# A change to a kernel

A Trainium2 kernel in raw Bass. Each change is traced through the code before it is run; then its result is given, and at the end why.

## The inputs

The reference program's inputs, by name, type and shape:

~~~text
L0_attn_x: float32 [8, 512, 128]
L0_attn_W_in: float32 [128, 1056]
L0_attn_A_log: float32 [32]
L0_attn_dt_bias: float32 [32]
L0_attn_B_norm_bias: float32 [1, 64]
L0_attn_C_norm_bias: float32 [1, 64]
L0_attn_W_out: float32 [256, 128]
L0_ffn_W_r: float32 [128, 128]
L0_ffn_W_k: float32 [128, 128]
L0_ffn_W_v: float32 [128, 128]
L0_ffn_mu_r: float32 [128]
L0_ffn_mu_k: float32 [128]
~~~

## The kernel

This version passes the check below. Parts that the changes do not touch are left out, as marked.

~~~python
from contextlib import ExitStack
import numpy as np
import concourse.bass as bass
from concourse import mybir
F32 = mybir.dt.float32
I32 = mybir.dt.int32
ALU = mybir.AluOpType
ACT = mybir.ActivationFunctionType
AX_X = mybir.AxisListType.X
B, T, D = 8, 512, 128
L = 64
NC_ = T // L
NQ = B // 2
NT = NC_ * NQ
H, P, R, N = 32, 8, 2, 64
DI = H * P
G3 = R + 1
O_BC, O_Z, O_X, O_S = 0, G3 * N, G3 * N + DI, G3 * N + DI + DI * R
NS = 3 * H
WCOLS = O_S + NS
AK = 8
MAX_A = 68.0 / (0.5 * L / 2)
EPS_LN, EPS_RMS = 1e-5, 1e-6
SCALE2_INV = float(N * R)
MAGIC = 1.5 * 2.0 ** 23
TWO_PI_HI = 6.28125
TWO_PI_LO = float(2 * np.pi - 6.28125)
PI_IN = 3.1415925
MOM = 6
FLAG_AT = 6
LA_AT, B_AT, PRE_AT, EG_AT, ANG_AT = 5, 8, 17, 20, 28
F_AT, TABLES_AT = 10, 15
P_B, P_CUM, P_F, P_S = 2, 4, 6, 8
FAC_POW = MOM + 3
CONSTS = ["ident", "strict", "tri", "ones", "centre", "late", "early", "shift", "edge", "hot"]
# ... lines 36 to 52 left out
    return np.concatenate([mats[n] for n in CONSTS], axis=1).astype(np.float32)
def build(nc, x, w_in, a_log, dt_bias, bc_bias, w_out, w_r, w_k, w_v, mu, consts, out, force_general=False):
    ctx = ExitStack()
    with ctx:
        def sb(name, *shape, dt=F32):
            return ctx.enter_context(nc.sbuf_tensor(name, list(shape), dt))
        def sem(name):
            return ctx.enter_context(nc.semaphore(name))
        def at(buf, i):
            if isinstance(i, int):
                return buf[:, i, :]
            return buf[:, bass.ds(i, 1), :].rearrange("p a n -> p (a n)")
        def wait_past(eng, semaphore, value):
            if not isinstance(value, int) or value > 0:
                eng.wait_ge(semaphore, value)
        def steps(eng, n, body, first=1):
            for k in range(first):
                body(k)
            with eng.Fori(first, n) as k:
                body(k)
        x_all = sb("x_all", 128, NT, D)
        xnT_all = sb("xnT_all", 128, NT, 128)
        o_all = sb("o_all", 128, NT, D)
        w_sb = sb("w_sb", 128, WCOLS)
        cm = sb("cm", 128, len(CONSTS), 128)
# ... lines 78 to 83 left out
        dtb_sb = sb("dtb_sb", 128, H)
        negA = sb("negA", 128, H)
# ... lines 86 to 88 left out
        small = sb("small", 128, NT, NS)
        dt_all = sb("dt_all", 128, NT, H)
        g_all = sb("g_all", 128, NT, H)
        b_all = sb("b_all", 128, NT, H)
        la_all = sb("la_all", 128, NT, H)
        ec_all = sb("ec_all", 128, NT, H)
        eg_all = sb("eg_all", 128, NT, H)
        f_all = sb("f_all", 128, NT, H)
        cs_all = sb("cs_all", 128, NT, 4 * H)
# ... lines 98 to 101 left out
        halfn = sb("halfn", 128, 8)
        epst = sb("epst", 128, 4)
        one = sb("one", 128, 1)
        bank = [ctx.enter_context(nc.psum_tensor(f"bank{n}", [128, 512], F32)) for n in range(8)]
        def c_(name):
            return cm[:, CONSTS.index(name), :]
        s_x = [sem(f"x_loaded{k}") for k in range(4)]
        s_w = sem("w_in_loaded")
        s_w2 = sem("other_weights_loaded")
        s_a = sem("decay_inputs_loaded")
        s_c = sem("consts_loaded")
        s_ones = sem("fills_done")
        prep = sem("prep_vector")
        bn8 = sb("bn8", 128, AK, 6)
        mo8 = sb("mo8", 128, 6, AK)
        rs8 = sb("rs8", 128, AK)
        xn8 = sb("xn8", 128, AK, D)
        xt8 = sb("xt8", 128, AK, 128)
        a_st, a_mo, a_rs, a_xn, a_tr, a_ev, a_mm, a_sm = (sem(n) for n in (
            "a_stats", "a_moments", "a_rstd", "a_normed", "a_transposed", "a_evacuated", "a_projected", "a_small"))
        v2, s2, p2 = sem("tables_vector"), sem("tables_scalar"), sem("tables_tensor")
        mean8 = sem("a_means")
        halfpi = sb("halfpi", 128, 1)
        mdt = sb("mdt", 128, NT)
        def scratch(n):
            return o_all[:].rearrange("p t d -> p (t d)")[:, n * NT * H:(n + 1) * NT * H]\
                .rearrange("p (t h) -> p t h", h=H)
        pre3 = scratch(0)
        turns = scratch(1)
        ang = scratch(2)
        ang_in = scratch(3)
        def flat(buf):
            return buf[:].rearrange("p t h -> p (t h)")
        xt = sb("xt", 128, 2, 128)
# ... lines 136 to 169 left out
        S = {n: sem(n) for n in names}
        G = {n: sem("g_" + n) for n in ("oh x1k fk_ps fk_sb s1 y_ps yk p_ps st zero done".split())}
# ... lines 172 to 190 left out
        C = {n: sem("c_" + n) for n in cnames}
# ... lines 192 to 194 left out
        def chunks(eng, body):
            for k in range(2):
                body(k, k % 2)
            with eng.Fori(1, NC_ // 2 - 1) as cc:
                for par in range(2):
                    body(cc * 2 + par, par)
            for k in range(NC_ - 2, NC_ + 2):
                body(k, k % 2)
# ... lines 203 to 208 left out
        def moments(dve, stats, mo, n, chain, base, eps):
            n = n if isinstance(n, slice) else slice(0, n)
            even, odd = stats[:, n, 1], stats[:, n, 4]
            nc.vector.tensor_tensor(mo[:, 0, n], even, odd, ALU.add).then_inc(chain, 1)
            nc.vector.tensor_tensor(mo[:, 1, n], even, odd, ALU.subtract).then_inc(chain, 1)
            nc.vector.tensor_tensor(mo[:, 2, n], stats[:, n, 2], stats[:, n, 5], ALU.add).then_inc(chain, 1)
            dve.wait_ge(chain, base + 2)
            nc.vector.tensor_tensor(mo[:, 3, n], mo[:, 1, n], mo[:, 1, n], ALU.mult).then_inc(chain, 1)
            dve.wait_ge(chain, base + 4)
            nc.vector.scalar_tensor_tensor(out=mo[:, 4, n], in0=mo[:, 3, n], scalar=float(D // 4),
                                           in1=mo[:, 2, n], op0=ALU.mult, op1=ALU.add).then_inc(chain, 1)
            dve.wait_ge(chain, base + 5)
            nc.vector.tensor_scalar(mo[:, 5, n], mo[:, 4, n], 1.0 / D, float(eps), ALU.mult, ALU.add).then_inc(chain, 1)
        block = ctx.enter_context(nc.Block())
        @block.sync
        def _(sp_):
            for k in range(NC_ // 2):
                for h in range(2):
                    for q in range(0, NQ, 1):
                        (sp_ if q % 2 else sp_).dma_start(
                            x_all[64 * h:64 * h + 64, 8 * k + q:8 * k + q + 5:4, :],
                            x[2 * q + h, 2 * k * L:2 * (k + 1) * L, :].rearrange("(c l) d -> l c d", l=L),
                        ).then_inc(s_x[k], 16)
            with sp_.Fori(0, NC_) as c:
                sp_.wait_ge(C["outv"], (c + 1) * NQ)
                for h in range(2):
                    sp_.dma_start(
                        out.rearrange("(q h) (c l) d -> h c l q d", h=2, l=L)[h, bass.ds(c, 1)]
                        .rearrange("a l q d -> (a l) q d"),
                        o_all[64 * h:64 * h + 64, bass.ds(c * NQ, NQ)]).then_inc(stored, 16)
            sp_.wait_ge(stored, 2 * 16 * NC_)
        @block.gpsimd
        def _(pool):
            for dst, src in ((wo_sb[:], w_out.rearrange("(k p) n -> p k n", p=128)), (wr_sb[:], w_r), (wk_sb[:], w_k),
                             (wv_sb[:], w_v), (mu_sb[:], mu), (bcb_sb[:], bc_bias.partition_broadcast(128))):
                pool.dma_start(dst, src).then_inc(s_w2, 16)
            nc.gpsimd.memset(halfn[:], -0.5).then_inc(s_ones, 1)
            nc.gpsimd.memset(epst[:], EPS_RMS).then_inc(s_ones, 1)
            nc.gpsimd.memset(one[:], 1.0).then_inc(s_ones, 1)
            nc.gpsimd.memset(st[:], 0.0).then_inc(S["st_zero"], 1)
            nc.gpsimd.memset(dup[:], 0.0).then_inc(S["st_zero"], 1)
            nc.gpsimd.memset(curT[:, 1], 0.0).then_inc(S["st_zero"], 1)
            pool.wait_ge(s_ones, 3)
            with pool.Fori(0, NT // AK) as k:
                pool.wait_ge(a_mo, (k + 1) * MOM)
                nc.gpsimd.tensor_tensor(rs8[:], mo8[:, 5, :], halfn[:, 0:AK], ALU.pow).then_inc(a_rs, 1)
            def early(n, par):
                pool.wait_ge(S["bc_ready"], n + 1)
                pool.wait_ge(S["cb_ready"], n)
                nc.gpsimd.tensor_tensor(prod[:], bc[:, par, 0:R * N].rearrange("p (r n) -> p r n", r=R),
                                        bc[:, par, R * N:].unsqueeze(1).broadcast_to([128, R, N]),
                                        ALU.mult).then_inc(S["prod_ready"], 1)
                pool.wait_ge(S["sq_done"], n + 1)
                nc.gpsimd.tensor_tensor(mse[:], msb[:, par], epst[:, 0:R], ALU.add).then_inc(S["mse_ready"], 1)
                pool.wait_ge(S["mse_ready"], n + 1)
                nc.gpsimd.tensor_tensor(rb[:, par], mse[:], halfn[:, 0:R], ALU.pow).then_inc(S["rb_ready"], 1)
                pool.wait_ge(S["rb_ready"], n + 1)
                if not isinstance(n, int) or n >= 2:
                    pool.wait_ge(S["x1_ready"], n - 1)
                nc.gpsimd.tensor_tensor(wx[:, par], at(eg_all, n).unsqueeze(2).broadcast_to([128, H, R]),
                                        rb[:, par].unsqueeze(1).broadcast_to([128, H, R]),
                                        ALU.mult).then_inc(S["w_ready"], 1)
                pool.wait_ge(S["cb_ready"], n + 1)
                if not isinstance(n, int) or n >= 2:
                    pool.wait_ge(S["d1_ready"], n - 1)
                nc.gpsimd.tensor_tensor(cbr[:, par], cb[:], rb[:, par], ALU.mult).then_inc(S["cbr_ready"], 1)
                pool.wait_ge(S["d1_ready"], n + 1)
                if not isinstance(n, int) or n >= 2:
                    pool.wait_ge(S["ys_ready"], n - 1)
                nc.gpsimd.tensor_tensor(dg[:, par].rearrange("p (h e) -> p h e", e=P),
                                        d1[:].rearrange("p (h e) -> p h e", e=P),
                                        at(g_all, n).unsqueeze(2).broadcast_to([128, H, P]),
                                        ALU.mult).then_inc(S["dg_ready"], 1)
# ... lines 282 to 322 left out
            def chunk(k, par):
# ... lines 324 to 328 left out
                nc.gpsimd.tensor_tensor(frs[:, n], fmo[:, 5, n], halfn[:, n], ALU.pow).then_inc(C["pow"], 1)
                if has(k):
                    wait_past(pool, C["r_ps"], k)
                    nc.gpsimd.tensor_tensor(prevT[:, :, 0:1], curT[:, 1 - par, :, L - 1:L],
                                            one[:].unsqueeze(1).broadcast_to([128, B, 1]), ALU.mult).then_inc(C["carried"], 1)
                if isinstance(k, int) and k < 2:
                    for c in range(3 * k + 2, 3 * k + 5):
# ... lines 336 to 338 left out
        def _(act):
            act.dma_start(negA[:], a_log.partition_broadcast(128)).then_inc(s_a, 16)
            act.dma_start(dtb_sb[:], dt_bias.partition_broadcast(128)).then_inc(s_a, 16)
            act.dma_start(cm[:], consts.rearrange("p (n m) -> p n m", m=128)).then_inc(s_c, 16)
            act.dma_start(w_sb[:, O_S:], w_in[:, O_S:]).then_inc(s_w, 16)
            act.dma_start(w_sb[:, 0:O_S], w_in[:, 0:O_S]).then_inc(s_w, 16)
            act.wait_ge(s_a, 32)
            nc.scalar.activation(negA[:], negA[:], ACT.Exp).then_inc(s2, 1)
            def first_phase(k):
                for j in range(2):
                    act.wait_ge(a_tr, k * 2 + j + 1)
                    wait_past(act, a_mm, k * 2 + j)
                    nc.scalar.activation(xt8[:, 4 * j:4 * j + 4], bank[j][:], ACT.Copy).then_inc(a_ev, 1)
                for j in range(2):
                    act.wait_ge(a_ev, k * 2 + j + 1)
                    nc.scalar.activation(xnT_all[:, bass.ds(k * AK + 4 * j, 4)], xt8[:, 4 * j:4 * j + 4],
                                         ACT.Copy).then_inc(a_sm, 1)
                    act.wait_ge(a_mm, k * 2 + j + 1)
                    nc.scalar.activation(small[:, bass.ds(k * AK + 4 * j, 4)],
                                         bank[2 + j][:, 0:4 * NS].rearrange("p (t s) -> p t s", t=4),
                                         ACT.Copy).then_inc(a_sm, 1)
            steps(act, NT // AK, first_phase)
            act.wait_ge(v2, 1)
            nc.scalar.activation(dt_all[:], dt_all[:], ACT.Exp).then_inc(s2, 1)
            act.wait_ge(a_sm, 4 * NT // AK)
            nc.scalar.activation(b_all[:], small[:, :, H:2 * H], ACT.Tanh, scale=0.5).then_inc(s2, 1)
            act.wait_ge(v2, 2)
            nc.scalar.activation(dt_all[:], dt_all[:], ACT.Ln).then_inc(s2, 1)
            act.wait_ge(prep, FLAG_AT)
            for j in range(2):
                act.wait_ge(p2, P_CUM)
                nc.scalar.activation(ec_all[:, 16 * j:16 * j + 16].rearrange("p t h -> p (t h)"), bank[j][:],
                                     ACT.Exp, scale=flag[:, 0:1]).then_inc(s2, 1)
                nc.scalar.activation(eg_all[:, 16 * j:16 * j + 16].rearrange("p t h -> p (t h)"), bank[j][:],
                                     ACT.Exp, scale=flag[:, 1:2]).then_inc(s2, 1)
            for j in range(2):
                act.wait_ge(p2, P_F)
                nc.scalar.activation(f_all[:, 16 * j:16 * j + 16].rearrange("p t h -> p (t h)"), bank[2 + j][:],
                                     ACT.Exp).then_inc(s2, 1)
            nc.scalar.activation(b_all[:], la_all[:], ACT.Exp).then_inc(s2, 1)
            act.wait_ge(v2, ANG_AT)
            for slot, src, scale, bias in ((0, turns, -1.0, halfpi[:, 0:1]), (3, turns, -1.0, halfpi[:, 0:1]),
                                           (2, ang_in, 1.0, 0.0), (1, ang_in, -1.0, 0.0)):
                nc.scalar.activation(cs_all[:, :, slot * H:slot * H + H], src[:], ACT.Sin, scale=scale,
                                     bias=bias).then_inc(s2, 1)
            def copy_in(n, par):
                if not isinstance(n, int) or n >= 2:
                    act.wait_ge(S["x_ps"], n - 1)
                nc.scalar.activation(xt[:, par], at(xnT_all, n), ACT.Copy).then_inc(S["xt_copied"], 1)
            def squares(n, par):
                act.wait_ge(S["bc_ready"], n + 1)
                if not isinstance(n, int) or n >= 2:
                    act.wait_ge(S["rb_ready"], n - 1)
                act.wait_ge(S["sq_done"], n)
                for r in range(R):
                    nc.scalar.activation(junk[:, r * N:r * N + N], bank[0][:, r * N:r * N + N], ACT.Square,
                                         scale=float(N) ** -0.5, accum_out=msb[:, par, r:r + 1])
                nc.scalar.activation(junk[:, R * N:], bank[0][:, R * N:G3 * N], ACT.Square, scale=float(N) ** -0.5,
                                     accum_out=at(csq_all, n)).then_inc(S["sq_done"], 1)
            def gates(n, par):
                act.wait_ge(S["x_ps"], n + 1)
# ... lines 400 to 426 left out
            def late_o(i):
                act.wait_ge(S["o_ps"], i + 1)
                nc.scalar.activation(at(o_all, i), bank[7][:, 0:D], ACT.Copy).then_inc(S["o_sb"], 1)
# ... lines 430 to 445 left out
            copy_in(0, 0)
            copy_in(1, 1)
# ... lines 448 to 462 left out
            def chunk(k, par):
# ... lines 464 to 481 left out
                if has(k):
# ... lines 483 to 490 left out
                    nc.scalar.activation(th[:].rearrange("p q d -> p (q d)"), bank[2][:], ACT.Tanh,
                                         scale=0.5).then_inc(C["th"], 1)
            chunks(act, chunk)
        @block.tensor
        def _(pe):
            pe.wait_ge(s_c, 16)
            pe.wait_ge(s_w, 32)
            def first_phase(k):
                for j in range(2):
                    wait_past(pe, a_ev, k * 2 + j)
                    for t in range(4 * j, 4 * j + 4):
                        pe.wait_ge(a_xn, k * AK + t + 1)
                        mm = nc.tensor.transpose(bank[j][:, (t % 4) * 128:(t % 4) * 128 + 128], xn8[:, t], c_("ident"))
                    mm.then_inc(a_tr, 1)
                for j in range(2):
                    pe.wait_ge(a_ev, k * 2 + j + 1)
                    wait_past(pe, a_sm, (k * 2 + j) * 2)
                    for t in range(4 * j, 4 * j + 4):
                        mm = nc.tensor.matmul(bank[2 + j][:, (t % 4) * NS:(t % 4) * NS + NS], xt8[:, t], w_sb[:, O_S:],
                                              start=True, stop=True)
                    mm.then_inc(a_mm, 1)
            steps(pe, NT // AK, first_phase)
            pe.wait_ge(a_sm, 4 * NT // AK)
            pe.wait_ge(v2, B_AT)
            bf = b_all[:].rearrange("p t h -> p (t h)")
            lf = la_all[:].rearrange("p t h -> p (t h)")
            E = NQ * H
            for j in range(2):
# ... lines 519 to 521 left out
                nc.tensor.matmul(bank[4 + j][:, 0:w], c_("edge"), bf[:, 512 * j + E:512 * j + E + w], start=False,
                                 stop=True, skip_group_check=True).then_inc(p2, 1)
            pe.wait_ge(v2, LA_AT)
            for j in range(2):
                nc.tensor.matmul(bank[j][:], c_("centre"), lf[:, 512 * j:512 * j + 512], start=True,
                                 stop=True).then_inc(p2, 1)
            for j in range(2):
                nc.tensor.matmul(bank[2 + j][:], c_("late"), lf[:, 512 * j:512 * j + 512], start=True, stop=False,
                                 skip_group_check=True)
                w = 512 if j == 0 else 512 - E
                nc.tensor.matmul(bank[2 + j][:, 0:w], c_("early"), lf[:, 512 * j + E:512 * j + E + w], start=False,
                                 stop=True, skip_group_check=True).then_inc(p2, 1)
            pe.wait_ge(v2, PRE_AT)
            mt, pre = flat(dt_all), flat(pre3)
            for j in range(2):
                nc.tensor.matmul(bank[6 + j][:], c_("tri"), mt[:, 512 * j:512 * j + 512], start=True, stop=False)
                nc.tensor.matmul(bank[6 + j][:], c_("ones"), pre[:, 512 * j:512 * j + 512], start=False,
                                 stop=True).then_inc(p2, 1)
            def project(n, par):
                pe.wait_ge(S["xt_copied"], n + 1)
                pe.wait_ge(S["z_silu"], n)
                nc.tensor.matmul(bank[0][:, 0:O_X], xt[:, par], w_sb[:, 0:O_X], start=True, stop=True)\
                    .then_inc(S["zbc_ps"], 1)
                pe.wait_ge(S["x_silu"], n)
                nc.tensor.matmul(bank[1][:], xt[:, par], w_sb[:, O_X:O_S], start=True, stop=True)\
                    .then_inc(S["x_ps"], 1)
            def turn(n, par):
                pe.wait_ge(S["dup1"], n + 1)
# ... lines 550 to 597 left out
            def y_turn(i, par):
                pe.wait_ge(S["y_ready"], i + 1)
                pe.wait_ge(S["yt_sb"], i)
                for k in range(2):
                    mm = nc.tensor.transpose(bank[6][:, k * 128:k * 128 + 128], y[:, par, k * 128:k * 128 + 128],
                                             c_("ident"))
                mm.then_inc(S["yt_ps"], 1)
            def y_out(i):
                pe.wait_ge(S["yt_sb"], i + 1)
                pe.wait_ge(S["o_sb"], i)
                for k in range(2):
                    mm = nc.tensor.matmul(bank[7][:, 0:D], yt[:, k], wo_sb[:, k], start=(k == 0), stop=(k == 1))
                mm.then_inc(S["o_ps"], 1)
# ... lines 611 to 641 left out
            pe.wait_ge(prep, FLAG_AT)
            pe.wait_ge(s2, F_AT)
            fl = pe.value_load(flag_i[0:1, 0:1], min_val=0, max_val=1)
            with pe.If(fl > 0):
# ... lines 646 to 680 left out
        def _(dve):
            vec = nc.vector
            dve.wait_ge(s2, 1)
            vec.tensor_reduce(flag[:, 2:3], negA[:], AX_X, ALU.max).then_inc(prep, 1)
            dve.wait_ge(prep, 1)
            vec.tensor_scalar(flag[:, 0:1], flag[:, 2:3], -1.0 if force_general else MAX_A, None, ALU.is_le)\
                .then_inc(prep, 1)
            dve.wait_ge(prep, 2)
            vec.tensor_scalar(flag[:, 1:2], flag[:, 0:1], -1.0, None, ALU.mult).then_inc(prep, 1)
            vec.tensor_copy(flag_i[:], flag[:, 0:1]).then_inc(prep, 1)
            vec.tensor_scalar(negA[:], negA[:], -1.0, None, ALU.mult).then_inc(prep, 1)
            vec.memset(halfpi[:], float(np.pi / 2)).then_inc(prep, 1)
            dve.wait_ge(s_w2, 16 * 6)
            vec.tensor_scalar(one_less_mu[:], mu_sb[:], -1.0, 1.0, ALU.mult, ALU.add).then_inc(s_mix, 1)
            for n, (w_, m) in enumerate(((wk_sb, 1), (wr_sb, 0))):
                vec.tensor_scalar(w_cur[:, n], w_[:], mu_sb[:, m:m + 1], None, ALU.mult).then_inc(s_mix, 1)
            vec.tensor_scalar(wv_half[:], wv_sb[:], 0.5, None, ALU.mult).then_inc(s_mix, 1)
            dve.wait_ge(s_mix, 1)
            for n, (w_, m) in enumerate(((wk_sb, 1), (wr_sb, 0))):
                vec.tensor_scalar(w_prev[:, n], w_[:], one_less_mu[:, m:m + 1], None, ALU.mult).then_inc(s_mix, 1)
            for k4 in range(4):
                dve.wait_ge(s_x[k4], 16 * 8)
            def first_phase(k):
                for t in range(AK):
                    vec.bn_stats(bn8[:, t], at(x_all, k * AK + t)).then_inc(a_st, 1)
                dve.wait_ge(a_st, (k + 1) * AK)
                wait_past(dve, a_rs, k)
                moments(dve, bn8, mo8, AK, a_mo, k * MOM, EPS_LN)
                vec.tensor_scalar(mo8[:, 1, :], mo8[:, 0, :], 0.5, None, ALU.mult).then_inc(mean8, 1)
                dve.wait_ge(mean8, k + 1)
                dve.wait_ge(a_rs, k + 1)
                wait_past(dve, a_tr, k * 2)
                for t in range(AK):
                    vec.tensor_scalar(xn8[:, t], at(x_all, k * AK + t), mo8[:, 1, t:t + 1], rs8[:, t:t + 1],
                                      ALU.subtract, ALU.mult).then_inc(a_xn, 1)
            steps(dve, NT // AK, first_phase)
            chain = [0]
            def link(ins):
                chain[0] += 1
                ins.then_inc(v2, 1)
                return chain[0]
            dve.wait_ge(a_sm, 4 * NT // AK)
            dve.wait_ge(s_a, 32)
            dve.wait_ge(prep, FLAG_AT)
            link(vec.tensor_tensor(dt_all[:], small[:, :, 0:H], dtb_sb[:].unsqueeze(1).broadcast_to([128, NT, H]), ALU.add))
            dve.wait_ge(s2, 2)
            link(vec.tensor_scalar(dt_all[:], dt_all[:], 1e9, 1.0, ALU.min, ALU.add))
            dve.wait_ge(s2, 4)
            link(vec.tensor_scalar(dt_all[:], dt_all[:], 1e-4, 0.5, ALU.max, ALU.min))
            link(vec.tensor_scalar(b_all[:], b_all[:], 0.5, 0.5, ALU.mult, ALU.add))
            dve.wait_ge(v2, 3)
            la = link(vec.tensor_tensor(la_all[:], dt_all[:], negA[:].unsqueeze(1).broadcast_to([128, NT, H]), ALU.mult))
            assert la == LA_AT
            dve.wait_ge(v2, 4)
            link(vec.tensor_tensor(g_all[:], b_all[:], dt_all[:], ALU.mult))
            link(vec.tensor_reduce(mdt[:], dt_all[:], AX_X, ALU.add))
            dve.wait_ge(v2, 6)
            assert link(vec.tensor_tensor(b_all[:], dt_all[:], g_all[:], ALU.subtract)) == B_AT
            dve.wait_ge(v2, B_AT)
            mt3 = dt_all
            link(vec.scalar_tensor_tensor(out=mt3[:], in0=small[:, :, 2 * H:], scalar=1.0 / H,
                                          in1=mdt[:].unsqueeze(2).broadcast_to([128, NT, H]), op0=ALU.mult, op1=ALU.mult))
            link(vec.memset(pre3[:, 0:NQ], 0.0))
            for c in range(1, NC_):
                dve.wait_ge(v2, chain[0])
                n = link(vec.tensor_tensor(pre3[:, NQ * c:NQ * c + NQ], pre3[:, NQ * c - NQ:NQ * c],
                                           mt3[:, NQ * c - NQ:NQ * c], ALU.add))
            assert n == PRE_AT, n
            dve.wait_ge(s2, 10)
            dve.wait_ge(p2, P_B)
            for j in range(2):
                link(vec.tensor_tensor(flat(turns)[:, 512 * j:512 * j + 512], bank[4 + j][:],
                                       flat(g_all)[:, 512 * j:512 * j + 512], ALU.add))
            dve.wait_ge(v2, chain[0])
            assert link(vec.tensor_tensor(eg_all[:], turns[:], eg_all[:], ALU.mult)) == EG_AT
            dve.wait_ge(p2, P_S)
            dve.wait_ge(v2, EG_AT)
            for j in range(2):
                link(vec.tensor_scalar(flat(turns)[:, 512 * j:512 * j + 512], bank[6 + j][:], float(1 / (2 * np.pi)),
                                       MAGIC, ALU.mult, ALU.add))
            dve.wait_ge(v2, chain[0])
            link(vec.tensor_scalar(turns[:], turns[:], MAGIC, None, ALU.subtract))
            dve.wait_ge(v2, chain[0])
            for j in range(2):
                cols = slice(512 * j, 512 * j + 512)
                link(vec.scalar_tensor_tensor(out=flat(ang)[:, cols], in0=flat(turns)[:, cols], scalar=-TWO_PI_HI,
                                              in1=bank[6 + j][:], op0=ALU.mult, op1=ALU.add))
            dve.wait_ge(v2, chain[0])
            link(vec.scalar_tensor_tensor(out=ang[:], in0=turns[:], scalar=-TWO_PI_LO, in1=ang[:], op0=ALU.mult,
                                          op1=ALU.add))
            dve.wait_ge(v2, chain[0])
            link(vec.scalar_tensor_tensor(out=turns[:], in0=ang[:], scalar=-1.0, in1=ang[:], op0=ALU.mult, op1=ALU.max))
            n = link(vec.tensor_scalar(ang_in[:], ang[:], -PI_IN, PI_IN, ALU.max, ALU.min))
            assert n == ANG_AT, n
            def early(n, par, general):
                dve.wait_ge(S["zbc_ps"], n + 1)
                if not isinstance(n, int) or n >= 2:
# ... lines 778 to 780 left out
                vec.tensor_tensor(rot[:], bc[:, par].rearrange("p (g a n) -> p g a n", g=G3, a=2).unsqueeze(3)
                                  .broadcast_to([128, G3, 2, 2, H]),
                                  at(cs_all, n).rearrange("p (a j n) -> p a j n", a=2, j=2).unsqueeze(1)
                                  .broadcast_to([128, G3, 2, 2, H]), ALU.mult).then_inc(S["rotated"], 1)
                dve.wait_ge(S["prod_ready"], n + 1)
                vec.tensor_reduce(cb[:], prod[:], AX_X, ALU.add).then_inc(S["cb_ready"], 1)
# ... lines 787 to 836 left out
                    vec.tensor_scalar(oh[:, 0], c_("ones"), hot, None, ALU.mult).then_inc(G["oh"], 1)
# ... lines 838 to 963 left out
def kernel(L0_attn_x, L0_attn_W_in, L0_attn_A_log, L0_attn_dt_bias, L0_attn_B_norm_bias, L0_attn_C_norm_bias,
# ... lines 965 to 985 left out
    args = [nc.dram_tensor(n, a.shape, mybir.dt.from_np(a.dtype), kind="ExternalInput").ap() for n, a in arrays.items()]
    out = nc.dram_tensor("out", (B, T, D), F32, kind="ExternalOutput").ap()
# ... lines 988 to 991 left out
~~~

## The check

Each version is built for the chip and then run in the instruction-level simulator with its race detector on. The run must end, and the outputs must be finite and agree with the reference within bounds. A version can fail by a data race, a semaphore race, a deadlock, NaN or inf, wrong values, a read of memory that it has not written, or a refusal by the build. The simulator fills memory that was never written with NaN and refuses most reads of bytes that still belong to an earlier tile.

## Change 1, to the kernel above

~~~diff
--- before.py
+++ after.py
@@ -28,9 +28,10 @@
 PI_IN = 3.1415925
 MOM = 6
 FLAG_AT = 6
-LA_AT, B_AT, PRE_AT, EG_AT, ANG_AT = 5, 8, 17, 20, 28
-F_AT, TABLES_AT = 10, 15
-P_B, P_CUM, P_F, P_S = 2, 4, 6, 8
+S_A, S_LN, S_CUM, F_AT, TABLES_AT = 1, 3, 7, 9, 18
+MIN_AT, SIG_AT, CLIP_AT, LA_AT, MT_AT, PRE_AT, ANG_AT, EG_AT = 2, 3, 5, 7, 9, 17, 29, 32
+G_AT, B_AT = 2, 4
+P_CUM, P_S, P_F, P_B = 2, 4, 6, 8
 FAC_POW = MOM + 3
 CONSTS = ["ident", "strict", "tri", "ones", "centre", "late", "early", "shift", "edge", "hot"]
 def constants():
@@ -86,7 +87,7 @@
         bcb_sb = sb("bcb_sb", 128, G3 * N)
         flag = sb("flag", 128, 4)
         flag_i = sb("flag_i", 128, 1, dt=I32)
-        small = sb("small", 128, NT, NS)
+        th_all = sb("th_all", 128, NT, H)
         dt_all = sb("dt_all", 128, NT, H)
         g_all = sb("g_all", 128, NT, H)
         b_all = sb("b_all", 128, NT, H)
@@ -106,21 +107,22 @@
         def c_(name):
             return cm[:, CONSTS.index(name), :]
         s_x = [sem(f"x_loaded{k}") for k in range(4)]
-        s_w = sem("w_in_loaded")
+        s_w, s_wp = sem("w_scalars_loaded"), sem("w_in_loaded")
         s_w2 = sem("other_weights_loaded")
         s_a = sem("decay_inputs_loaded")
-        s_c = sem("consts_loaded")
+        s_c, s_c2 = sem("identity_loaded"), sem("consts_loaded")
         s_ones = sem("fills_done")
         prep = sem("prep_vector")
-        bn8 = sb("bn8", 128, AK, 6)
-        mo8 = sb("mo8", 128, 6, AK)
-        rs8 = sb("rs8", 128, AK)
+        bn8 = sb("bn8", 128, 2, AK, 6)
+        mo8 = sb("mo8", 128, 2, 6, AK)
+        mean8 = sb("mean8", 128, 2, AK)
+        rs8 = sb("rs8", 128, 2, AK)
         xn8 = sb("xn8", 128, AK, D)
         xt8 = sb("xt8", 128, AK, 128)
-        a_st, a_mo, a_rs, a_xn, a_tr, a_ev, a_mm, a_sm = (sem(n) for n in (
-            "a_stats", "a_moments", "a_rstd", "a_normed", "a_transposed", "a_evacuated", "a_projected", "a_small"))
-        v2, s2, p2 = sem("tables_vector"), sem("tables_scalar"), sem("tables_tensor")
-        mean8 = sem("a_means")
+        a_st, a_mo, a_me, a_rs, a_xn, a_tr, a_ev, a_mm, a_sm, a_kept, a_dt, a_exp = (sem(n) for n in (
+            "a_stats", "a_moments", "a_means", "a_rstd", "a_normed", "a_transposed", "a_evacuated", "a_projected",
+            "a_lam_theta", "a_kept", "a_dt", "a_exp"))
+        v2, s2, p2, g2 = (sem("tables_" + n) for n in ("vector", "scalar", "tensor", "pool"))
         halfpi = sb("halfpi", 128, 1)
         mdt = sb("mdt", 128, NT)
         def scratch(n):
@@ -130,6 +132,7 @@
         turns = scratch(1)
         ang = scratch(2)
         ang_in = scratch(3)
+        wsum = pre3
         def flat(buf):
             return buf[:].rearrange("p t h -> p (t h)")
         xt = sb("xt", 128, 2, 128)
@@ -222,13 +225,10 @@
         block = ctx.enter_context(nc.Block())
         @block.sync
         def _(sp_):
-            for k in range(NC_ // 2):
+            for c in range(NC_):
                 for h in range(2):
-                    for q in range(0, NQ, 1):
-                        (sp_ if q % 2 else sp_).dma_start(
-                            x_all[64 * h:64 * h + 64, 8 * k + q:8 * k + q + 5:4, :],
-                            x[2 * q + h, 2 * k * L:2 * (k + 1) * L, :].rearrange("(c l) d -> l c d", l=L),
-                        ).then_inc(s_x[k], 16)
+                    sp_.dma_start(x_all[64 * h:64 * h + 64, NQ * c:NQ * c + NQ, :],
+                                  x.rearrange("(q h) (c l) d -> h c l q d", h=2, l=L)[h, c]).then_inc(s_x[c // 2], 16)
             with sp_.Fori(0, NC_) as c:
                 sp_.wait_ge(C["outv"], (c + 1) * NQ)
                 for h in range(2):
@@ -249,9 +249,19 @@
             nc.gpsimd.memset(dup[:], 0.0).then_inc(S["st_zero"], 1)
             nc.gpsimd.memset(curT[:, 1], 0.0).then_inc(S["st_zero"], 1)
             pool.wait_ge(s_ones, 3)
-            with pool.Fori(0, NT // AK) as k:
+            for k in range(NT // AK):
                 pool.wait_ge(a_mo, (k + 1) * MOM)
-                nc.gpsimd.tensor_tensor(rs8[:], mo8[:, 5, :], halfn[:, 0:AK], ALU.pow).then_inc(a_rs, 1)
+                if k >= 2:
+                    pool.wait_ge(a_xn, (k - 1) * AK)
+                nc.gpsimd.tensor_tensor(rs8[:, k % 2], mo8[:, k % 2, 5, :], halfn[:, 0:AK], ALU.pow).then_inc(a_rs, 1)
+            for j in range(2):
+                t = slice(16 * j, 16 * j + 16)
+                pool.wait_ge(v2, CLIP_AT - 1 + j)
+                nc.gpsimd.tensor_tensor(g_all[:, t], b_all[:, t], dt_all[:, t], ALU.mult).then_inc(g2, 1)
+            for j in range(2):
+                t = slice(16 * j, 16 * j + 16)
+                pool.wait_ge(g2, 1 + j)
+                nc.gpsimd.tensor_tensor(b_all[:, t], dt_all[:, t], g_all[:, t], ALU.subtract).then_inc(g2, 1)
             def early(n, par):
                 pool.wait_ge(S["bc_ready"], n + 1)
                 pool.wait_ge(S["cb_ready"], n)
@@ -337,54 +347,69 @@
             chunks(pool, chunk)
         @block.scalar
         def _(act):
+            act.dma_start(cm[:, 0], consts[:, 0:128]).then_inc(s_c, 16)
+            act.dma_start(w_sb[:, O_S:], w_in[:, O_S:]).then_inc(s_w, 16)
             act.dma_start(negA[:], a_log.partition_broadcast(128)).then_inc(s_a, 16)
             act.dma_start(dtb_sb[:], dt_bias.partition_broadcast(128)).then_inc(s_a, 16)
-            act.dma_start(cm[:], consts.rearrange("p (n m) -> p n m", m=128)).then_inc(s_c, 16)
-            act.dma_start(w_sb[:, O_S:], w_in[:, O_S:]).then_inc(s_w, 16)
-            act.dma_start(w_sb[:, 0:O_S], w_in[:, 0:O_S]).then_inc(s_w, 16)
+            act.dma_start(cm[:, 1:], consts[:, 128:].rearrange("p (n m) -> p n m", m=128)).then_inc(s_c2, 16)
+            act.dma_start(w_sb[:, 0:O_S], w_in[:, 0:O_S]).then_inc(s_wp, 16)
             act.wait_ge(s_a, 32)
             nc.scalar.activation(negA[:], negA[:], ACT.Exp).then_inc(s2, 1)
+            def copy_in(n, par):
+                if not isinstance(n, int) or n >= 2:
+                    act.wait_ge(S["x_ps"], n - 1)
+                nc.scalar.activation(xt[:, par], at(xnT_all, n), ACT.Copy).then_inc(S["xt_copied"], 1)
+            def lam_theta(k, j):
+                act.wait_ge(a_mm, k * 2 + j + 1)
+                ps = bank[2 + j][:, 0:4 * NS].rearrange("p (t s) -> p t s", t=4)
+                t = bass.ds(k * AK + 4 * j, 4)
+                nc.scalar.activation(b_all[:, t], ps[:, :, H:2 * H], ACT.Tanh, scale=0.5).then_inc(a_sm, 1)
+                nc.scalar.activation(th_all[:, t], ps[:, :, 2 * H:], ACT.Copy).then_inc(a_sm, 1)
+            def exp_dt(k):
+                act.wait_ge(a_dt, (k + 1) * 2)
+                dt = dt_all[:, bass.ds(k * AK, AK)]
+                nc.scalar.activation(dt, dt, ACT.Exp).then_inc(a_exp, 1)
             def first_phase(k):
                 for j in range(2):
                     act.wait_ge(a_tr, k * 2 + j + 1)
-                    wait_past(act, a_mm, k * 2 + j)
+                    wait_past(act, a_mm, k * 2 + j - 1)
+                    wait_past(act, a_kept, k * 2 + j - 1)
                     nc.scalar.activation(xt8[:, 4 * j:4 * j + 4], bank[j][:], ACT.Copy).then_inc(a_ev, 1)
                 for j in range(2):
                     act.wait_ge(a_ev, k * 2 + j + 1)
                     nc.scalar.activation(xnT_all[:, bass.ds(k * AK + 4 * j, 4)], xt8[:, 4 * j:4 * j + 4],
-                                         ACT.Copy).then_inc(a_sm, 1)
-                    act.wait_ge(a_mm, k * 2 + j + 1)
-                    nc.scalar.activation(small[:, bass.ds(k * AK + 4 * j, 4)],
-                                         bank[2 + j][:, 0:4 * NS].rearrange("p (t s) -> p t s", t=4),
-                                         ACT.Copy).then_inc(a_sm, 1)
+                                         ACT.Copy).then_inc(a_kept, 1)
+                    lam_theta(k, j)
+                if not (isinstance(k, int) and k == 0):
+                    exp_dt(k - 1)
             steps(act, NT // AK, first_phase)
-            act.wait_ge(v2, 1)
-            nc.scalar.activation(dt_all[:], dt_all[:], ACT.Exp).then_inc(s2, 1)
-            act.wait_ge(a_sm, 4 * NT // AK)
-            nc.scalar.activation(b_all[:], small[:, :, H:2 * H], ACT.Tanh, scale=0.5).then_inc(s2, 1)
-            act.wait_ge(v2, 2)
-            nc.scalar.activation(dt_all[:], dt_all[:], ACT.Ln).then_inc(s2, 1)
+            exp_dt(NT // AK - 1)
+            for j in range(2):
+                act.wait_ge(v2, MIN_AT - 1 + j)
+                dt = dt_all[:, 16 * j:16 * j + 16]
+                nc.scalar.activation(dt, dt, ACT.Ln).then_inc(s2, 1)
             act.wait_ge(prep, FLAG_AT)
             for j in range(2):
-                act.wait_ge(p2, P_CUM)
+                act.wait_ge(p2, P_CUM - 1 + j)
                 nc.scalar.activation(ec_all[:, 16 * j:16 * j + 16].rearrange("p t h -> p (t h)"), bank[j][:],
                                      ACT.Exp, scale=flag[:, 0:1]).then_inc(s2, 1)
                 nc.scalar.activation(eg_all[:, 16 * j:16 * j + 16].rearrange("p t h -> p (t h)"), bank[j][:],
                                      ACT.Exp, scale=flag[:, 1:2]).then_inc(s2, 1)
-            for j in range(2):
-                act.wait_ge(p2, P_F)
+            copy_in(0, 0)
+            copy_in(1, 1)
+            for j in range(2):
+                act.wait_ge(p2, P_F - 1 + j)
                 nc.scalar.activation(f_all[:, 16 * j:16 * j + 16].rearrange("p t h -> p (t h)"), bank[2 + j][:],
                                      ACT.Exp).then_inc(s2, 1)
+            act.wait_ge(p2, P_B)
             nc.scalar.activation(b_all[:], la_all[:], ACT.Exp).then_inc(s2, 1)
-            act.wait_ge(v2, ANG_AT)
-            for slot, src, scale, bias in ((0, turns, -1.0, halfpi[:, 0:1]), (3, turns, -1.0, halfpi[:, 0:1]),
-                                           (2, ang_in, 1.0, 0.0), (1, ang_in, -1.0, 0.0)):
-                nc.scalar.activation(cs_all[:, :, slot * H:slot * H + H], src[:], ACT.Sin, scale=scale,
-                                     bias=bias).then_inc(s2, 1)
-            def copy_in(n, par):
-                if not isinstance(n, int) or n >= 2:
-                    act.wait_ge(S["x_ps"], n - 1)
-                nc.scalar.activation(xt[:, par], at(xnT_all, n), ACT.Copy).then_inc(S["xt_copied"], 1)
+            for j in range(2):
+                act.wait_ge(v2, ANG_AT - 6 + 6 * j)
+                t = slice(16 * j, 16 * j + 16)
+                for slot, src, scale, bias in ((0, turns, -1.0, halfpi[:, 0:1]), (3, turns, -1.0, halfpi[:, 0:1]),
+                                               (2, ang_in, 1.0, 0.0), (1, ang_in, -1.0, 0.0)):
+                    nc.scalar.activation(cs_all[:, t, slot * H:slot * H + H], src[:, t], ACT.Sin, scale=scale,
+                                         bias=bias).then_inc(s2, 1)
             def squares(n, par):
                 act.wait_ge(S["bc_ready"], n + 1)
                 if not isinstance(n, int) or n >= 2:
@@ -443,8 +468,6 @@
                     copy_in(i + 2, par)
                 if behind:
                     late_o(i - 1)
-            copy_in(0, 0)
-            copy_in(1, 1)
             act.wait_ge(S["st_zero"], 3)
             squares(0, 0)
             gates(0, 0)
@@ -494,49 +517,53 @@
         @block.tensor
         def _(pe):
             pe.wait_ge(s_c, 16)
-            pe.wait_ge(s_w, 32)
+            pe.wait_ge(s_w, 16)
             def first_phase(k):
                 for j in range(2):
-                    wait_past(pe, a_ev, k * 2 + j)
+                    wait_past(pe, a_ev, k * 2 + j - 1)
                     for t in range(4 * j, 4 * j + 4):
                         pe.wait_ge(a_xn, k * AK + t + 1)
                         mm = nc.tensor.transpose(bank[j][:, (t % 4) * 128:(t % 4) * 128 + 128], xn8[:, t], c_("ident"))
                     mm.then_inc(a_tr, 1)
                 for j in range(2):
                     pe.wait_ge(a_ev, k * 2 + j + 1)
-                    wait_past(pe, a_sm, (k * 2 + j) * 2)
+                    wait_past(pe, a_sm, (k * 2 + j - 1) * 2)
+                    wait_past(pe, a_dt, k * 2 + j - 1)
                     for t in range(4 * j, 4 * j + 4):
                         mm = nc.tensor.matmul(bank[2 + j][:, (t % 4) * NS:(t % 4) * NS + NS], xt8[:, t], w_sb[:, O_S:],
                                               start=True, stop=True)
                     mm.then_inc(a_mm, 1)
             steps(pe, NT // AK, first_phase)
+            pe.wait_ge(s_c2, 16)
+            lf = la_all[:].rearrange("p t h -> p (t h)")
+            bf = b_all[:].rearrange("p t h -> p (t h)")
+            E = NQ * H
+            for j in range(2):
+                pe.wait_ge(v2, LA_AT - 1 + j)
+                nc.tensor.matmul(bank[j][:], c_("centre"), lf[:, 512 * j:512 * j + 512], start=True,
+                                 stop=True).then_inc(p2, 1)
+            pe.wait_ge(v2, MT_AT)
+            mt, pre = flat(th_all), flat(pre3)
+            for j in range(2):
+                nc.tensor.matmul(bank[6 + j][:], c_("tri"), mt[:, 512 * j:512 * j + 512], start=True, stop=False)
+                pe.wait_ge(v2, PRE_AT)
+                nc.tensor.matmul(bank[6 + j][:], c_("ones"), pre[:, 512 * j:512 * j + 512], start=False,
+                                 stop=True).then_inc(p2, 1)
             pe.wait_ge(a_sm, 4 * NT // AK)
-            pe.wait_ge(v2, B_AT)
-            bf = b_all[:].rearrange("p t h -> p (t h)")
-            lf = la_all[:].rearrange("p t h -> p (t h)")
-            E = NQ * H
+            pe.wait_ge(a_dt, 2 * NT // AK)
+            for j in range(2):
+                nc.tensor.matmul(bank[2 + j][:], c_("late"), lf[:, 512 * j:512 * j + 512], start=True, stop=False,
+                                 skip_group_check=True)
+                w = 512 if j == 0 else 512 - E
+                nc.tensor.matmul(bank[2 + j][:, 0:w], c_("early"), lf[:, 512 * j + E:512 * j + E + w], start=False,
+                                 stop=True, skip_group_check=True).then_inc(p2, 1)
+            pe.wait_ge(g2, B_AT)
             for j in range(2):
                 nc.tensor.matmul(bank[4 + j][:], c_("shift"), bf[:, 512 * j:512 * j + 512], start=True, stop=False,
                                  skip_group_check=True)
                 w = 512 if j == 0 else 512 - E
                 nc.tensor.matmul(bank[4 + j][:, 0:w], c_("edge"), bf[:, 512 * j + E:512 * j + E + w], start=False,
                                  stop=True, skip_group_check=True).then_inc(p2, 1)
-            pe.wait_ge(v2, LA_AT)
-            for j in range(2):
-                nc.tensor.matmul(bank[j][:], c_("centre"), lf[:, 512 * j:512 * j + 512], start=True,
-                                 stop=True).then_inc(p2, 1)
-            for j in range(2):
-                nc.tensor.matmul(bank[2 + j][:], c_("late"), lf[:, 512 * j:512 * j + 512], start=True, stop=False,
-                                 skip_group_check=True)
-                w = 512 if j == 0 else 512 - E
-                nc.tensor.matmul(bank[2 + j][:, 0:w], c_("early"), lf[:, 512 * j + E:512 * j + E + w], start=False,
-                                 stop=True, skip_group_check=True).then_inc(p2, 1)
-            pe.wait_ge(v2, PRE_AT)
-            mt, pre = flat(dt_all), flat(pre3)
-            for j in range(2):
-                nc.tensor.matmul(bank[6 + j][:], c_("tri"), mt[:, 512 * j:512 * j + 512], start=True, stop=False)
-                nc.tensor.matmul(bank[6 + j][:], c_("ones"), pre[:, 512 * j:512 * j + 512], start=False,
-                                 stop=True).then_inc(p2, 1)
             def project(n, par):
                 pe.wait_ge(S["xt_copied"], n + 1)
                 pe.wait_ge(S["z_silu"], n)
@@ -639,6 +666,7 @@
                 y_turn(NT - 1, (NT - 1) % 2)
                 y_out(NT - 1)
             pe.wait_ge(s_w2, 16 * 6)
+            pe.wait_ge(s_wp, 16)
             pe.wait_ge(prep, FLAG_AT)
             pe.wait_ge(s2, F_AT)
             fl = pe.value_load(flag_i[0:1, 0:1], min_val=0, max_val=1)
@@ -680,7 +708,34 @@
         @block.vector
         def _(dve):
             vec = nc.vector
-            dve.wait_ge(s2, 1)
+            def first_stats(k):
+                dve.wait_ge(s_x[k], 64)
+                for t in range(AK):
+                    vec.bn_stats(bn8[:, k % 2, t], x_all[:, k * AK + t]).then_inc(a_st, 1)
+                dve.wait_ge(a_st, (k + 1) * AK)
+                moments(dve, bn8[:, k % 2], mo8[:, k % 2], AK, a_mo, k * MOM, EPS_LN)
+                vec.tensor_scalar(mean8[:, k % 2], mo8[:, k % 2, 0, :], 0.5, None, ALU.mult).then_inc(a_me, 1)
+            def biased_dt(k):
+                for j in range(2):
+                    t = slice(k * AK + 4 * j, k * AK + 4 * j + 4)
+                    dve.wait_ge(a_mm, k * 2 + j + 1)
+                    vec.tensor_tensor(dt_all[:, t], bank[2 + j][:, 0:4 * NS].rearrange("p (t s) -> p t s", t=4)[:, :, 0:H],
+                                      dtb_sb[:].unsqueeze(1).broadcast_to([128, 4, H]), ALU.add).then_inc(a_dt, 1)
+            first_stats(0)
+            dve.wait_ge(s_a, 32)
+            for k in range(NT // AK):
+                if k + 1 < NT // AK:
+                    first_stats(k + 1)
+                dve.wait_ge(a_me, k + 1)
+                dve.wait_ge(a_rs, k + 1)
+                if k >= 1:
+                    dve.wait_ge(a_tr, k * 2)
+                for t in range(AK):
+                    vec.tensor_scalar(xn8[:, t], x_all[:, k * AK + t], mean8[:, k % 2, t:t + 1], rs8[:, k % 2, t:t + 1],
+                                      ALU.subtract, ALU.mult).then_inc(a_xn, 1)
+                if k >= 1:
+                    biased_dt(k - 1)
+            dve.wait_ge(s2, S_A)
             vec.tensor_reduce(flag[:, 2:3], negA[:], AX_X, ALU.max).then_inc(prep, 1)
             dve.wait_ge(prep, 1)
             vec.tensor_scalar(flag[:, 0:1], flag[:, 2:3], -1.0 if force_general else MAX_A, None, ALU.is_le)\
@@ -698,80 +753,64 @@
             dve.wait_ge(s_mix, 1)
             for n, (w_, m) in enumerate(((wk_sb, 1), (wr_sb, 0))):
                 vec.tensor_scalar(w_prev[:, n], w_[:], one_less_mu[:, m:m + 1], None, ALU.mult).then_inc(s_mix, 1)
-            for k4 in range(4):
-                dve.wait_ge(s_x[k4], 16 * 8)
-            def first_phase(k):
-                for t in range(AK):
-                    vec.bn_stats(bn8[:, t], at(x_all, k * AK + t)).then_inc(a_st, 1)
-                dve.wait_ge(a_st, (k + 1) * AK)
-                wait_past(dve, a_rs, k)
-                moments(dve, bn8, mo8, AK, a_mo, k * MOM, EPS_LN)
-                vec.tensor_scalar(mo8[:, 1, :], mo8[:, 0, :], 0.5, None, ALU.mult).then_inc(mean8, 1)
-                dve.wait_ge(mean8, k + 1)
-                dve.wait_ge(a_rs, k + 1)
-                wait_past(dve, a_tr, k * 2)
-                for t in range(AK):
-                    vec.tensor_scalar(xn8[:, t], at(x_all, k * AK + t), mo8[:, 1, t:t + 1], rs8[:, t:t + 1],
-                                      ALU.subtract, ALU.mult).then_inc(a_xn, 1)
-            steps(dve, NT // AK, first_phase)
             chain = [0]
-            def link(ins):
+            def link(ins, value=None):
                 chain[0] += 1
                 ins.then_inc(v2, 1)
+                assert value in (None, chain[0]), (value, chain[0])
                 return chain[0]
+            tiles_of = lambda j: slice(16 * j, 16 * j + 16)
+            for j in range(2):
+                if j == 1:
+                    biased_dt(NT // AK - 1)
+                dve.wait_ge(a_exp, 2 * j + 2)
+                dt = dt_all[:, tiles_of(j)]
+                link(vec.tensor_scalar(dt, dt, 1e9, 1.0, ALU.min, ALU.add), MIN_AT - 1 + j)
             dve.wait_ge(a_sm, 4 * NT // AK)
-            dve.wait_ge(s_a, 32)
-            dve.wait_ge(prep, FLAG_AT)
-            link(vec.tensor_tensor(dt_all[:], small[:, :, 0:H], dtb_sb[:].unsqueeze(1).broadcast_to([128, NT, H]), ALU.add))
-            dve.wait_ge(s2, 2)
-            link(vec.tensor_scalar(dt_all[:], dt_all[:], 1e9, 1.0, ALU.min, ALU.add))
-            dve.wait_ge(s2, 4)
-            link(vec.tensor_scalar(dt_all[:], dt_all[:], 1e-4, 0.5, ALU.max, ALU.min))
-            link(vec.tensor_scalar(b_all[:], b_all[:], 0.5, 0.5, ALU.mult, ALU.add))
-            dve.wait_ge(v2, 3)
-            la = link(vec.tensor_tensor(la_all[:], dt_all[:], negA[:].unsqueeze(1).broadcast_to([128, NT, H]), ALU.mult))
-            assert la == LA_AT
-            dve.wait_ge(v2, 4)
-            link(vec.tensor_tensor(g_all[:], b_all[:], dt_all[:], ALU.mult))
+            link(vec.tensor_scalar(b_all[:], b_all[:], 0.5, 0.5, ALU.mult, ALU.add), SIG_AT)
+            dve.wait_ge(v2, SIG_AT)
+            for j in range(2):
+                dve.wait_ge(s2, S_LN - 1 + j)
+                dt = dt_all[:, tiles_of(j)]
+                link(vec.tensor_scalar(dt, dt, 1e-4, 0.5, ALU.max, ALU.min), CLIP_AT - 1 + j)
+            for j in range(2):
+                dve.wait_ge(v2, CLIP_AT - 1 + j)
+                link(vec.tensor_tensor(la_all[:, tiles_of(j)], dt_all[:, tiles_of(j)],
+                                       negA[:].unsqueeze(1).broadcast_to([128, 16, H]), ALU.mult), LA_AT - 1 + j)
             link(vec.tensor_reduce(mdt[:], dt_all[:], AX_X, ALU.add))
-            dve.wait_ge(v2, 6)
-            assert link(vec.tensor_tensor(b_all[:], dt_all[:], g_all[:], ALU.subtract)) == B_AT
-            dve.wait_ge(v2, B_AT)
-            mt3 = dt_all
-            link(vec.scalar_tensor_tensor(out=mt3[:], in0=small[:, :, 2 * H:], scalar=1.0 / H,
-                                          in1=mdt[:].unsqueeze(2).broadcast_to([128, NT, H]), op0=ALU.mult, op1=ALU.mult))
+            dve.wait_ge(v2, LA_AT + 1)
+            link(vec.scalar_tensor_tensor(out=th_all[:], in0=th_all[:], scalar=1.0 / H,
+                                          in1=mdt[:].unsqueeze(2).broadcast_to([128, NT, H]), op0=ALU.mult,
+                                          op1=ALU.mult), MT_AT)
             link(vec.memset(pre3[:, 0:NQ], 0.0))
             for c in range(1, NC_):
                 dve.wait_ge(v2, chain[0])
                 n = link(vec.tensor_tensor(pre3[:, NQ * c:NQ * c + NQ], pre3[:, NQ * c - NQ:NQ * c],
-                                           mt3[:, NQ * c - NQ:NQ * c], ALU.add))
+                                           th_all[:, NQ * c - NQ:NQ * c], ALU.add))
             assert n == PRE_AT, n
-            dve.wait_ge(s2, 10)
-            dve.wait_ge(p2, P_B)
-            for j in range(2):
-                link(vec.tensor_tensor(flat(turns)[:, 512 * j:512 * j + 512], bank[4 + j][:],
+            for j in range(2):
+                cols = slice(512 * j, 512 * j + 512)
+                tf, af, inf = flat(turns)[:, cols], flat(ang)[:, cols], flat(ang_in)[:, cols]
+                dve.wait_ge(p2, P_S - 1 + j)
+                link(vec.tensor_scalar(tf, bank[6 + j][:], float(1 / (2 * np.pi)), MAGIC, ALU.mult, ALU.add))
+                dve.wait_ge(v2, chain[0])
+                link(vec.tensor_scalar(tf, tf, MAGIC, None, ALU.subtract))
+                dve.wait_ge(v2, chain[0])
+                link(vec.scalar_tensor_tensor(out=af, in0=tf, scalar=-TWO_PI_HI, in1=bank[6 + j][:], op0=ALU.mult,
+                                              op1=ALU.add))
+                dve.wait_ge(v2, chain[0])
+                link(vec.scalar_tensor_tensor(out=af, in0=tf, scalar=-TWO_PI_LO, in1=af, op0=ALU.mult, op1=ALU.add))
+                dve.wait_ge(v2, chain[0])
+                link(vec.scalar_tensor_tensor(out=tf, in0=af, scalar=-1.0, in1=af, op0=ALU.mult, op1=ALU.max))
+                n = link(vec.tensor_scalar(inf, af, -PI_IN, PI_IN, ALU.max, ALU.min))
+                assert n == ANG_AT - 6 + 6 * j, n
+            dve.wait_ge(s2, S_CUM)
+            for j in range(2):
+                dve.wait_ge(p2, P_B - 1 + j)
+                link(vec.tensor_tensor(flat(wsum)[:, 512 * j:512 * j + 512], bank[4 + j][:],
                                        flat(g_all)[:, 512 * j:512 * j + 512], ALU.add))
             dve.wait_ge(v2, chain[0])
-            assert link(vec.tensor_tensor(eg_all[:], turns[:], eg_all[:], ALU.mult)) == EG_AT
-            dve.wait_ge(p2, P_S)
-            dve.wait_ge(v2, EG_AT)
-            for j in range(2):
-                link(vec.tensor_scalar(flat(turns)[:, 512 * j:512 * j + 512], bank[6 + j][:], float(1 / (2 * np.pi)),
-                                       MAGIC, ALU.mult, ALU.add))
-            dve.wait_ge(v2, chain[0])
-            link(vec.tensor_scalar(turns[:], turns[:], MAGIC, None, ALU.subtract))
-            dve.wait_ge(v2, chain[0])
-            for j in range(2):
-                cols = slice(512 * j, 512 * j + 512)
-                link(vec.scalar_tensor_tensor(out=flat(ang)[:, cols], in0=flat(turns)[:, cols], scalar=-TWO_PI_HI,
-                                              in1=bank[6 + j][:], op0=ALU.mult, op1=ALU.add))
-            dve.wait_ge(v2, chain[0])
-            link(vec.scalar_tensor_tensor(out=ang[:], in0=turns[:], scalar=-TWO_PI_LO, in1=ang[:], op0=ALU.mult,
-                                          op1=ALU.add))
-            dve.wait_ge(v2, chain[0])
-            link(vec.scalar_tensor_tensor(out=turns[:], in0=ang[:], scalar=-1.0, in1=ang[:], op0=ALU.mult, op1=ALU.max))
-            n = link(vec.tensor_scalar(ang_in[:], ang[:], -PI_IN, PI_IN, ALU.max, ALU.min))
-            assert n == ANG_AT, n
+            link(vec.tensor_tensor(eg_all[:], wsum[:], eg_all[:], ALU.mult), EG_AT)
             def early(n, par, general):
                 dve.wait_ge(S["zbc_ps"], n + 1)
                 if not isinstance(n, int) or n >= 2:
~~~

### Trace

1. Hunks in order.
- Constants: new chain values; `F_AT`=9, `TABLES_AT`=18, `EG_AT`=32.
- `small` is replaced by `th_all`.
- Semaphores are split (`s_w`/`s_wp`, `s_c`/`s_c2`); `bn8`, `mo8`, `rs8` are double-buffered; the semaphore `a_means`, formerly named `mean8`, is now `a_me`, and `mean8` is a new buffer with two halves; `a_kept`, `a_dt`, `a_exp`, `g2` are new.
- `wsum = pre3`, an alias of scratch 0 in `o_all`.
- Sync: 2 x-DMAs per chunk on `s_x[c // 2]`.
- Pool: unrolled pow; `g_all` and `b_all` products move here.
- Scalar: DMAs reordered; `lam_theta` reads `bank[2+j]`; `exp_dt`; tables split by half; `copy_in(0,0)`, `copy_in(1,1)` move up.
- Tensor: looser waits, a new `a_dt` wait, table matmuls reordered, `s_wp` wait.
- Vector: `first_stats`, `biased_dt` reading `bank[2+j]`, chain renumbered.

2. x loads. `NC_`=8, `NQ`=4, `NT`=32, `AK`=8, four groups. Chunks 2k and 2k+1 fill tiles 8k..8k+7 with 4 DMAs, 64 in total. `dve.wait_ge(s_x[k], 64)` is the full count. `s_c`, `s_w`, `s_c2`, `s_wp` each have one DMA and a wait of 16. `cm[:, 0]` is "ident", the only constant used before `pe.wait_ge(s_c2, 16)`. These close.

3. Counts. `v2`: min 1,2; sigmoid 3; clip 4,5; la 6,7; `mdt` 8; theta 9; memset 10; seven adds end at 17; angle chains end at 23 and 29; `wsum` 30,31; `eg_all` 32. All match the asserts. `s2`: negA 1, Ln 2,3, ec/eg 4..7, f 8,9, b 10, Sin 11..18, matching `S_LN`, `S_CUM`, `F_AT`, `TABLES_AT`. `p2`: centre 1,2; tri/ones 3,4; late/early 5,6; shift/edge 7,8. `g2` ends at 4 = `B_AT`.

4. Double-buffered statistics. Vector order: stats(0), stats(1), xn(0), stats(2), xn(1), biased(0), stats(3), xn(2), biased(1), xn(3), biased(2). Does stats(2) overwrite `mo8[:, 0]` under pool's pow(0)? `dve.wait_ge(a_rs, 1)` at k=0 precedes it. Pool's k=2 write of `rs8[:, 0]` waits `a_xn` ≥ 8, the end of xn(0). For `mean8[:, 0]`, rewritten in stats(2) and read by xn(0): `a_st` ≥ 24 waits on later VectorE instructions, and the Trainium skill, "PSUM — Partial Sum Buffer", states that the VectorE queue is strict FIFO. `mean8` reads `mo8[.., 0, :]`, covered by the wait `base + 2` in `moments`.

5. Loosened first-phase waits. PE transposes (k,j) overwrite `bank[j]`, last read by evacuation (k-1,j), number 2(k-1)+j+1 = 2k+j-1. That is the new wait; k=1,j=0 gives 1 and k=3,j=1 gives 6. The scalar rewrite of the `xt8` half j waits `a_mm` and `a_kept` ≥ 2k+j-1, its two previous readers. PE matmul (k,j) into `bank[2+j]` waits `a_sm` ≥ (2k+j-1)·2 (both `lam_theta(k-1,j)` reads) and `a_dt` ≥ 2k+j-1 (`biased_dt(k-1)` half j). The writer is ordered against both readers.

6. Is there a cycle? PE matmul (1,0) needs `a_dt` ≥ 1, from biased(0), which follows xn(1). That needs `a_tr` ≥ 2 and `a_mm` ≥ 1, both from group 0. Scalar `exp_dt(0)` runs at the end of phase 1 and needs `a_dt` ≥ 2, also biased(0). At the end, vector waits `a_exp` ≥ 2 (end of scalar phase 2, needing `a_mm` 6 and biased(1), both available). Then `biased_dt(3)` needs `a_mm` 7, 8; matmul (3,1) needs `a_dt` ≥ 6, from biased(2), already issued. `exp_dt(3)` gives `a_exp`=4. Every wait is reachable.

7. The two readers of `bank[2+j]`. Scalar: `act.wait_ge(a_mm, k * 2 + j + 1)`, then `activation(b_all[:, t], ps[:, :, H:2 * H], ACT.Tanh…)` and the Copy of `ps[:, :, 2 * H:]`. Vector: `dve.wait_ge(a_mm, k * 2 + j + 1)`, then `tensor_tensor(dt_all[:, t], bank[2 + j][:, 0:4 * NS]…[:, :, 0:H], …)`. Both cover all 128 partitions of one bank, at disjoint columns. In the passing version only the ScalarE copy into `small` read that bank.

8. Does anything order biased(k) against `lam_theta(k,j)`? Take k=0. Before biased(0), vector has waited `a_tr` ≥ 2, `a_rs` ≥ 2, `a_me` and `a_mm`. `a_tr` ≥ 2 means transposes (0,1), which waited on no scalar semaphore. `a_mm` ≥ 1 implies `a_ev` ≥ 1, and `a_mm` ≥ 2 implies `a_ev` ≥ 2; both evacuations precede `lam_theta(0,0)` in the scalar stream. No vector wait on `a_sm` exists until `dve.wait_ge(a_sm, 4 * NT // AK)`, after all four groups. Conversely, scalar waits `a_dt` ≥ 2 only in `exp_dt(0)`, after `lam_theta(1,1)`. The pair is unordered.

9. Later groups. biased(1) follows `a_tr` ≥ 4; transposes (1,1) waited `a_ev` ≥ 2, group 0 only. Then `a_mm` ≥ 3 implies `a_ev` ≥ 3, again before `lam_theta(1,0)`. The last group has the same gap: `biased_dt(3)` follows `a_exp` ≥ 2, which is phase 2's end, so both engines are released by the same `a_mm` 7 and 8. The Trainium skill, "PSUM — Partial Sum Buffer", states that two engines on one bank and quadrant collide, ScalarE read with VectorE read included, whether or not the columns are disjoint. It adds that readers then get wrong data. This is a PSUM bank conflict, present from k=0.

10. Table phase, banks. Centre matmuls into `bank[0]`, `bank[1]` follow `a_ev` ≥ 8 from matmul (3,1). Late/early into `bank[2+j]` wait `a_sm` ≥ 16 and `a_dt` ≥ 8. `bank[6+j]` is read by vector only after `p2` ≥ 3+j; `bank[4+j]` after `p2` ≥ 7+j. Each has a single reading engine.

11. `wsum` over `pre3`. The write of half 0 waits `p2` ≥ 7, after the "ones" matmuls (3, 4); the Trainium skill, "TensorE: Matmul & The Clock Gate", states matmuls complete in program order. The vector's own `pre3` chain is covered by later `v2` waits. The read of `g_all` follows `g2` ≥ 4 through PE's wait before shift.

12. `b_all`. Pool half 0 waits `v2` ≥ 4, beyond `SIG_AT`=3, and the clip was issued after `dve.wait_ge(v2, SIG_AT)`. The subtraction waits `g2` ≥ 1+j. Scalar's `Exp` into `b_all` waits `p2` ≥ 8, after the last PE read and, through PE, after pool.

13. `dt_all`, `negA`, `th_all`. Min half 0 waits `a_exp` ≥ 2, tiles 0..15; Ln waits `v2` ≥ 1+j; clip waits `s2` ≥ 2+j. `mdt` reads all tiles after the wait for 5. The removed `dve.wait_ge(prep, FLAG_AT)` guarded the read of negated `negA`. The write is now many VectorE instructions and completed waits earlier (`s_mix` ≥ 1 follows it), so only a strict detector would object. `th_all` is written by `lam_theta` and scaled after `a_sm` ≥ 16. `copy_in(0,0)` reads `xnT_all` tile 0, whose copy is covered by the `a_kept` waits in phase 1.

14. The waits for `TABLES_AT` and `EG_AT` lie in left-out lines and are not judged, nor are the users of "hot" and `c_("ones")` on vector.

15. Weighing. Counts, asserts and liveness close. The first fault is the unordered ScalarE and VectorE reads of `bank[2]` and `bank[3]` (`lam_theta` against `biased_dt`). The missing order holds on every schedule and in all four groups, ahead of the weaker `negA` question. The forecast is a PSUM bank conflict reported as a data race; a pass needs a detector that ignores read-against-read on one bank.

Verdict before the run: it fails with a data race (chance of passing: 22 in 100).

### Result

The version failed with a data race.

~~~text
PsumBankConflict: PSUM bank conflict (core 0): DVE READ(bank2) and the earlier Activation READ(bank2) both use PSUM bank 2, partitions 0-31, and nothing orders them: the earlier instruction is Activation instruction #12 and engine DVE is only synchronized with Activation instructions through #8.
Prior Instruction I-888 : ACT Activation out=[dt.float32@th_all_set:[[1024, 128], [1, 128]]] in=[dt.float32@bank2_set+64:[[512, 128], [96, 4], [1, 32]], 0, 1, 0] func=ActivationFunctionType.Copy  update:S[a_lam_theta]++1
Current Instruction I-3120 : DVE TensorTensor wait:S[a_projected]>=1 out=[dt.float32@dt_all_set:[[1024, 128], [1, 128]]] in=[dt.float32@bank2_set:[[512, 128], [96, 4], [1, 32]], dt.float32@dtb_sb_set:[[32, 128], [0, 4], [1, 32]]] op=AluOpType.add  update:S[a_dt]++1
~~~

## Trying a fix

Steps 7 to 9 found this fault: I-3120 is the `biased_dt` add, I-888 the theta Copy in `lam_theta`, both reading bank 2, with only `a_projected` waited. VectorE needs a wait on `a_sm` for both ScalarE reads of that half; `a_kept` would not cover them.

~~~diff
--- before.py
+++ after.py
@@ -720,4 +720,5 @@
                     t = slice(k * AK + 4 * j, k * AK + 4 * j + 4)
                     dve.wait_ge(a_mm, k * 2 + j + 1)
+                    dve.wait_ge(a_sm, (k * 2 + j + 1) * 2)
                     vec.tensor_tensor(dt_all[:, t], bank[2 + j][:, 0:4 * NS].rearrange("p (t s) -> p t s", t=4)[:, :, 0:H],
                                       dtb_sb[:].unsqueeze(1).broadcast_to([128, 4, H]), ALU.add).then_inc(a_dt, 1)
~~~

Each half adds two to `a_sm`, so the new wait covers Tanh and Copy of the same bank; the next matmul there already waits `a_dt`, closing the other direction. No cycle appears: `lam_theta(k, j)` depends on `biased_dt(k - 1)` at latest, and `exp_dt(k - 1)` comes after it. The `negA` read without its old `prep` wait, and left-out users of the renumbered counts, remain the smaller risks. Chance of passing: 82 in 100.

The patched version passed the check.

The pass confirms that a wait on `a_sm`, in the one helper that serves all four groups, removes the conflict without a cycle; the patched version was not run on a chip. It cures the fault: VectorE's read of each half now comes after both ScalarE reads of the same bank, and the rest of the change stays. The kept `a_mm` wait is now implied. A wait on `a_dt` in `lam_theta` is another place, untested. The `negA` read without its old `prep` wait drew no objection.

## Why change 1 failed

The rule that decides the case is in the Trainium skill, "PSUM — Partial Sum Buffer": two engines must not use one bank and quadrant at once, reads against reads and disjoint columns included. Before the change, VectorE took its columns from `small` after `a_sm` ≥ 16, so ScalarE alone read these banks in the first phase. By that page a chip would raise `PSUM_COLLISION` and mostly return wrong data when the reads overlap in time.

The trace in hindsight. The forecast was right. Steps 7 and 8 decided it, and step 9 supplied the rule. The last sentence of step 7 holds for the first phase only: in the version before the change the `f_all` Exp reads `bank[2 + j]` as well, but also on ScalarE, so nothing turns on it. The result settles the doubt of step 15: the detector does report read against read on one bank. The second doubt, the removed `dve.wait_ge(prep, FLAG_AT)` before the `negA` read in step 13, was not reported: `dve.wait_ge(s_mix, 1)` waits for a VectorE instruction issued after the negation, which covers the negation by the queue order that step 4 used. Step 14 left the unprinted lines unjudged.

To carry over. When a change lets a second engine read or write a PSUM bank and quadrant that another engine uses, check that the accesses of the two are ordered against each other, reads against reads included; a shared wait on the producing matmul does not, and disjoint columns of one bank and quadrant still collide.
